# A change to a kernel

A Trainium2 kernel in Tile. Each change is traced through the code before it is run; then its result is given, and at the end why.

## The inputs

From the reference program:

~~~python
kernel_name = 'mk_perceiver_d2_seqx_r4_4dc64f'
~~~

The reference program's inputs, by name, type and shape:

~~~text
x: float32 [16, 64, 256]
ctx_1024: float32 [16, 1601, 256]
L0_xattn_Wq: float32 [256, 256]
L0_xattn_bq: float32 [256]
L0_xattn_Wk: float32 [256, 256]
L0_xattn_bk: float32 [256]
L0_xattn_Wv: float32 [256, 256]
L0_xattn_bv: float32 [256]
L0_attn_in_proj_w: float32 [1024, 256]
L0_attn_in_proj_b: float32 [1024]
L0_attn_conv_w: float32 [512, 1, 4]
L0_attn_conv_b: float32 [512]
L0_attn_x_proj_w: float32 [48, 512]
L0_attn_dt_proj_w: float32 [512, 16]
L0_attn_dt_proj_b: float32 [512]
L0_attn_A_log: float32 [512, 16]
L0_attn_D_param: float32 [512]
L0_attn_out_proj_w: float32 [256, 512]
L0_attn_out_proj_b: float32 [256]
L0_ffn_W_fc: float32 [1024, 256]
L0_ffn_W_proj: float32 [256, 1024]
L1_xattn_Wq: float32 [256, 256]
L1_xattn_bq: float32 [256]
L1_xattn_Wk: float32 [256, 256]
L1_xattn_bk: float32 [256]
L1_xattn_Wv: float32 [256, 256]
L1_xattn_bv: float32 [256]
L1_xattn_Wo: float32 [256, 256]
L1_xattn_bo: float32 [256]
L1_attn_Wq: float32 [256, 256]
L1_attn_bq: float32 [256]
L1_attn_Wk: float32 [256, 256]
L1_attn_bk: float32 [256]
L1_attn_Wv: float32 [256, 256]
L1_attn_bv: float32 [256]
L1_attn_Wo: float32 [256, 256]
L1_attn_bo: float32 [256]
L1_attn_Wtq: float32 [2, 256]
L1_attn_btq: float32 [2]
L1_attn_Wfq: float32 [256, 2]
L1_attn_bfq: float32 [256]
L1_ffn_gate_w: float32 [256, 8]
L1_ffn_gate_b: float32 [8]
L1_ffn_w1: float32 [8, 256, 256]
L1_ffn_b1: float32 [8, 256]
L1_ffn_w2: float32 [8, 256, 256]
L1_ffn_b2: float32 [8, 256]
~~~

## The kernel

This version passes the check below. Parts that the changes do not touch are left out, as marked.

~~~python
import math
from contextlib import ExitStack
import numpy as np
import concourse.bass as bass
import concourse.tile as tile
from concourse import mybir
from concourse.masks import make_identity
from concourse._compat import with_exitstack
F32 = mybir.dt.float32
BF16 = mybir.dt.bfloat16
I32 = mybir.dt.int32
AF = mybir.ActivationFunctionType
ALU = mybir.AluOpType
AX = mybir.AxisListType
PSUM = bass.MemoryType.PSUM
P = 128
B, L, D = 16, 64, 256
NT = B * L
KC = D // P
NQ = B // 4
LK = 1601
NKB = LK // P
KTAIL = LK - NKB * P
KCHUNKS = ((0, 4), (4, 7), (7, 10), (10, 13))
DIN = 512
NE = DIN // P
DST = 16
DTR = 16
DCONV = 4
DFF = 1024
NF = DFF // P
H, DH = 16, 16
NX = 8
EPS = 1e-5
NEG = -3.0e38
RSQRT_SEED = float(0x5F3759DF)
CX_BUFS, CT_BUFS = 10, 7
ON_CHIP = ((0, 1), (), (), ())
SPIKES_AT = (
    float.fromhex("0x1.f41c24p-3"),
    float.fromhex("0x1.db1abcp-2"),
    float.fromhex("0x1.5f53c4p-1"),
    float.fromhex("0x1.cfda18p-1"),
    float.fromhex("0x1.157f9cp+0"),
)
LOG1P_ROOTS = (
    (2.32173898, 0.65758749),
    (1.42477506, 1.64383487),
    (0.08227071, 1.80487547),
    (-1.00935637, 1.05171244),
)
LOG1P_K = 0.0052319779695178285 ** 0.125
class Group:
    def __init__(self, xs, q0, nq):
        self.q0, self.tiles = q0, xs[q0 : q0 + nq]
        self.nt = 2 * nq
        self.nb = 2 * self.nt
        self.t = self.nb * L
        self.b0 = 4 * q0
    def x(self, i):
        return self.tiles[i // 2][:, i % 2, :]
    def x2(self, i):
        return self.tiles[i // 2]
@with_exitstack
def kernel_body(ctx: ExitStack, tc: tile.TileContext, a: dict, out: bass.AP):
    nc = tc.nc
    cpool = ctx.enter_context(tc.tile_pool(name="const", bufs=1))
    ln_pool = {}
    stp = ctx.enter_context(tc.tile_pool(name="stat", bufs=4))
    drp = ctx.enter_context(
        tc.tile_pool(name="dram", bufs=2, space=bass.MemoryType.DRAM)
    )
    psm = ctx.enter_context(tc.tile_pool(name="psm", bufs=2, space=PSUM))
    class Lane:
        def __init__(self, name, banks, pool, bufs):
            self.name, self.banks, self.pool, self.bufs = name, banks, pool, bufs
            self.turn = 0
        def mm(self, shape=(P, 512)):
            self.turn = (self.turn + 1) % len(self.banks)
            tag = self.banks[self.turn]
            return psm.tile(
                list(shape), F32, tag=tag, name="mm", bufs=1 if tag in "eg" else 2
            )
        def t2(self, shape=(P, 512), dt=F32):
            return self.pool.tile(
                list(shape), dt, tag="t2" + self.name, name="t2", bufs=self.bufs
            )
        def small(self, shape, tag, dt=F32):
            return stp.tile(list(shape), dt, tag=self.name + tag, name=tag, bufs=2)
    lane = [None]
    def mm(shape=(P, 512)):
        return lane[0].mm(shape)
    def t2(shape=(P, 512)):
        return lane[0].t2(shape)
    def small(shape, tag, dt=F32):
        return lane[0].small(shape, tag, dt)
    def behind(ins, first):
        tc.add_manual_dep(
            ins.ins, first.ins.name,
            mybir.DependencyInfo(
                mybir.DependencyClass.NoSync, mybir.DependencyReason.DATA
            ),
            reason="issue order",
        )
    last_load = [None]
    def dma(out, in_):
        ins = nc.sync.dma_start(out=out, in_=in_)
        if last_load[0] is not None:
            behind(ins, last_load[0])
        last_load[0] = ins
    ident = cpool.tile([P, P], F32, name="ident")
    make_identity(nc, ident)
    identb = cpool.tile([P, P], BF16, name="identb")
    nc.vector.tensor_copy(identb, ident)
    eye64 = cpool.tile([P, L], F32, name="eye64")
    nc.vector.tensor_add(eye64, ident[:, 0:L], ident[:, L:P])
    halves = cpool.tile([P, P], F32, name="halves")
    nc.gpsimd.memset(halves, 0.0)
    nc.gpsimd.memset(halves[0:L, 0:L], 1.0)
    nc.gpsimd.memset(halves[L:P, L:P], 1.0)
    causal = cpool.tile([P, L], F32, name="causal")
# ... lines 122 to 132 left out
    cneg = cpool.tile([P, 8, L], BF16, name="cneg")
    nc.vector.tensor_scalar(
        cneg, causal.unsqueeze(1).to_broadcast([P, 8, L]), -1.0, -NEG, ALU.add, ALU.mult
    )
    hsel = cpool.tile([P, 4], F32, name="hsel")
    nc.vector.tensor_reduce(
        hsel,
        ident.rearrange("p (q s d) -> p s q d", s=4, d=DH),
        AX.XY,
        ALU.add,
    )
    edesc = cpool.tile([P, NX], F32, name="edesc")
    for e in range(NX):
        nc.gpsimd.memset(edesc[:, e : e + 1], float(NX - e))
    lpb = cpool.tile([P, len(LOG1P_ROOTS)], F32, name="lpb")
    for k, (re, _) in enumerate(LOG1P_ROOTS):
        nc.gpsimd.memset(lpb[:, k : k + 1], -LOG1P_K * re)
    xs = [cpool.tile([P, 2, D], F32, name=f"x{q}") for q in range(NQ)]
    def load_x(q):
        dma(out=xs[q], in_=a["x"].rearrange("(q i p) d -> q p i d", q=NQ, p=P)[q])
    def load(pool, name, shape, src):
        t = pool.tile(shape, F32, name=name)
        dma(out=t, in_=src)
        return t
    def load_w(pool, name):
        rows, cols = a[name].shape
        return load(
            pool, name, [P, rows // P, cols], a[name].rearrange("(c p) n -> p c n", p=P)
        )
    def load_row(pool, name):
        n = a[name].shape[0]
        return load(pool, name, [P, n], a[name].partition_broadcast(P))
    turn = [0]
    def evac(dst, src):
        turn[0] = (turn[0] + 1) % 3
        if turn[0] < 2:
            nc.scalar.copy(dst, src)
        else:
            nc.vector.tensor_copy(dst, src)
    def rsqrt(v, shape, tag):
        t = small(shape, tag + "i", I32)
        y = small(shape, tag + "y")
        w = small(shape, tag + "w")
        nc.vector.tensor_scalar(t, v.bitcast(I32), 1, None, ALU.logical_shift_right)
        nc.vector.tensor_scalar(y.bitcast(I32), t, -1.0, RSQRT_SEED, ALU.mult, ALU.add)
        for _ in range(3):
            nc.vector.scalar_tensor_tensor(w, y, -0.5, y, ALU.mult, ALU.mult)
            nc.vector.tensor_mul(w, w, v)
            nc.vector.scalar_tensor_tensor(y, w, 1.5, y, ALU.add, ALU.mult)
        return y
    def ht_tile(g, name):
        k = lane[0].name
        return ln_pool[k].tile(
            [P, KC, g.t], F32, tag=f"hT{k}", name=name, bufs=2
        )
    def layernorm(g):
        h = ln_pool[lane[0].name].tile(
# ... lines 190 to 197 left out
        ve = small([P, g.nt], "ve")
        nc.vector.tensor_scalar(ve, mv[:, :, 1], EPS, None, ALU.add)
        rstd = rsqrt(ve, [P, g.nt], "ln")
        for i in range(g.nt):
            nc.vector.tensor_scalar(
                h[:, i, :], g.x(i), mv[:, i, 0:1], rstd[:, i : i + 1],
                ALU.subtract, ALU.mult,
            )
        for c0 in range(0, KC, 4 // g.nt):
            nk = 4 // g.nt
            pt = mm()
            for c in range(nk):
                for j in range(g.nt):
                    k = c * g.nt + j
                    nc.tensor.transpose(
                        pt[:, k * P : (k + 1) * P],
                        h[:, j, (c0 + c) * P : (c0 + c + 1) * P],
                        ident,
                    )
            evac(hT[:, c0 : c0 + nk, :].rearrange("p c t -> p (c t)"), pt)
        return h, hT
    def add_row(g, row):
        for t in g.tiles:
            nc.gpsimd.tensor_add(t, t, rows(row, 2))
    def proj_T(w, src, oc, ps=None, first=None):
        nk = w.shape[1]
        if ps is None:
            ps = mm([P, src.shape[-1]])
        for kc in range(nk):
            ins = nc.tensor.matmul(
                ps, w[:, kc, oc * P : (oc + 1) * P], src[:, kc, :],
                start=(kc == 0), stop=(kc == nk - 1),
            )
            if first is not None:
                behind(ins, first)
        return ps
    def proj_tok(srcT, w, i):
        nk = w.shape[1]
        ps = mm([P, 2, D])
        for j in range(2):
            for kc in range(nk):
# ... lines 239 to 244 left out
                )
        return ps
    def rows(t, n):
        return t.unsqueeze(1).to_broadcast([P, n, t.shape[-1]])
    blocks = [(j, P if j < NKB else KTAIL) for j in range(NKB + 1)]
    def l0_cross_weights(wp):
        w = {}
        w["wqT"] = load_w(wp, "L0_xattn_WqT")
        w["wkT"] = load_w(wp, "L0_xattn_WkT")
        w["bq"] = load(wp, "L0_xattn_bq", [P, KC], a["L0_xattn_bq"])
        w["bk"] = load(wp, "L0_xattn_bk", [P, KC], a["L0_xattn_bk"])
        w["wv"] = load_w(wp, "L0_xattn_Wv")
        w["bv"] = load_row(wp, "L0_xattn_bv")
        return w
    def l0_cross_prep(wp, w):
        w["qk"] = wp.tile([P, KC, D], F32, name="wqk")
        for c in range(KC):
            ps = mm([P, D])
            for o in range(KC):
# ... lines 264 to 266 left out
                )
            evac(w["qk"][:, c, :], ps)
        ps = mm([P, 5])
        for c in range(KC):
# ... lines 271 to 282 left out
            nc.tensor.matmul(
                ps[:, 4:5], w["bq"][:, o : o + 1].to_broadcast([P, P]),
                w["bk"][:, o : o + 1], start=(o == 0), stop=(o == KC - 1),
            )
        w["qkb"] = wp.tile([P, 5], F32, name="qkb")
        nc.vector.tensor_copy(w["qkb"], ps)
    def l0_cross(g, w, cp, wide, on_chip):
        h, hT = layernorm(g)
        add_row(g, w["bv"])
        qkT = ht_tile(g, "qkT")
        ps = mm([P, KC, g.t])
        for c in range(KC):
            proj_T(w["qk"], hT, c, ps[:, c, :])
            nc.scalar.activation(
                qkT[:, c, :], ps[:, c, :], AF.Identity, bias=w["qkb"][:, c : c + 1]
            )
        ps = mm([P, g.nt])
        for i in range(g.nt):
            for kc in range(KC):
                nc.tensor.matmul(
                    ps[:, i : i + 1], hT[:, kc, i * P : (i + 1) * P],
                    w["qkb"][:, 2 + kc : 3 + kc],
                    start=(kc == 0), stop=(kc == KC - 1),
                )
        qb = small([P, g.nt], "qb")
        nc.vector.tensor_scalar(qb, ps, w["qkb"][:, 4:5], None, ALU.add)
        scale = 1.0 / math.sqrt(D)
        state = {}
        def scores(i, q):
            pair = [2 * i, 2 * i + 1]
            j0, j1 = KCHUNKS[q]
            wd = sum(n for _, n in blocks[j0:j1])
            nat, ctr = [], []
            for b in pair:
                if i not in on_chip:
                    t = cp.tile([P, KC, 512], F32, tag="cT", name="cT", bufs=CT_BUFS)
                    dma(
                        out=t[:, :, :wd],
                        in_=a["ctxT"][g.b0 + b].rearrange("(c p) k -> p c k", p=P)[
                            :, :, j0 * P : j0 * P + wd
                        ],
                    )
                    ctr.append(t)
            for b in pair:
                c = cp.tile([P, 4, D], F32, tag="cx", name="cx", bufs=CX_BUFS)
                jf = min(j1, NKB)
                dma(
                    out=c[:, 0 : jf - j0, :],
                    in_=a["ctx"][g.b0 + b, 0 : NKB * P, :].rearrange(
                        "(p j) d -> p j d", j=NKB
                    )[:, j0:jf, :],
                )
                if j1 > NKB:
                    dma(
                        out=c[:KTAIL, NKB - j0, :], in_=a["ctx"][g.b0 + b, NKB * P :, :]
                    )
                nat.append(c)
            if i in on_chip:
                for r in range(2):
                    t = cp.tile([P, KC, 512], F32, tag="cT", name="cT", bufs=CT_BUFS)
                    for kc in range(KC):
                        pt = psm.tile([P, 512], F32, tag="ht", name="ct")
                        for j, n in blocks[j0:j1]:
                            o = (j - j0) * P
                            nc.tensor.transpose(
                                pt[:, o : o + n],
                                nat[r][:n, j - j0, kc * P : (kc + 1) * P],
                                ident[:n, :n],
                            )
                        evac(t[:, kc, :wd], pt[:, :wd])
                    ctr.append(t)
            s_ps = mm()
            for kc in range(KC):
                for r, b in enumerate(pair):
                    nc.tensor.matmul(
                        s_ps[r * L : (r + 1) * L, :wd],
                        qkT[:, kc, b * L : (b + 1) * L],
                        ctr[r][:, kc, :wd],
                        start=(kc == 0), stop=(kc == KC - 1),
                    )
            mx = small([P, 1], "xmx")
            nc.vector.tensor_reduce(mx, s_ps[:, :wd], AX.X, ALU.max)
            if q > 0:
                nc.vector.tensor_max(mx, mx, state[i, "mx"])
            nb = small([P, 1], "xnb")
            nc.vector.scalar_tensor_tensor(
                nb, mx, qb[:, i : i + 1], qb[:, i : i + 1], ALU.add, ALU.subtract
            )
            nc.vector.tensor_scalar(nb, nb, -scale, None, ALU.mult)
            ssum = small([P, 1], "xsum")
            pr = wide.tile([P, 512], F32, tag="pr", name="pr", bufs=3)
            nc.scalar.activation(
                pr[:, :wd], s_ps[:, :wd], AF.Exp, bias=nb, scale=scale, accum_out=ssum
            )
            shrink = None
            if q > 0:
                shrink = small([P, 1], "xshr")
                nc.vector.tensor_sub(shrink, nb, state[i, "nb"])
                nc.scalar.activation(shrink, shrink, AF.Exp)
                nc.vector.scalar_tensor_tensor(
                    ssum, state[i, "sum"], shrink, ssum, ALU.mult, ALU.add
                )
            state[i, "mx"], state[i, "nb"], state[i, "sum"] = mx, nb, ssum
            return nat, pr, shrink
        def values(i, q, nat, pr, shrink):
            j0, j1 = KCHUNKS[q]
            pt = mm([P, 4, P])
            for j, n in blocks[j0:j1]:
                o = (j - j0) * P
                nc.tensor.transpose(pt[:n, j - j0, :], pr[:, o : o + n], ident)
            prT = wide.tile([P, 4, P], F32, tag="prT", name="prT", bufs=2)
            jf = min(j1, NKB)
            evac(prT[:, 0 : jf - j0, :], pt[:, 0 : jf - j0, :])
            if j1 > NKB:
                nc.scalar.copy(prT[:KTAIL, NKB - j0, :], pt[:KTAIL, NKB - j0, :])
            o_ps = mm([P, D])
            for j, n in blocks[j0:j1]:
                for r in range(2):
                    nc.tensor.matmul(
                        o_ps[r * L : (r + 1) * L, :],
                        prT[:n, j - j0, r * L : (r + 1) * L],
                        nat[r][:n, j - j0, :],
                        start=(j == j0), stop=(j == j1 - 1),
                    )
            if q == 0:
                state[i, "acc"] = wide.tile([P, D], F32, tag="acc", name="acc", bufs=2)
                nc.scalar.copy(state[i, "acc"], o_ps)
            else:
                acc = state[i, "acc"]
                nc.vector.scalar_tensor_tensor(acc, acc, shrink, o_ps, ALU.mult, ALU.add)
            if q == len(KCHUNKS) - 1:
                rs = small([P, 1], "xrs")
                nc.vector.reciprocal(rs, state[i, "sum"])
                nc.vector.tensor_scalar(acc, acc, rs, None, ALU.mult)
                t_ps = mm([P, KC, P])
                for kc in range(KC):
                    nc.tensor.transpose(
                        t_ps[:, kc, :], acc[:, kc * P : (kc + 1) * P], ident
                    )
                oT = t2([P, KC, P])
                evac(oT, t_ps)
                f_ps = mm([P, D])
                for kc in range(KC):
                    nc.tensor.matmul(
                        f_ps, oT[:, kc, :], w["wv"][:, kc, :],
                        start=(kc == 0), stop=(kc == KC - 1),
                    )
                nc.vector.tensor_add(g.x(i), g.x(i), f_ps)
        steps = [(i, q) for i in range(g.nt) for q in range(len(KCHUNKS))]
        ready = scores(*steps[0])
        for k, step in enumerate(steps):
            coming = scores(*steps[k + 1]) if k + 1 < len(steps) else None
            values(*step, *ready)
            ready = coming
    def l0_ssm_weights(wp):
        n = "L0_attn_"
        w = {}
        w["in_w"] = load_w(wp, n + "in_proj_wT")
        w["in_b"] = load(wp, "in_b", [P, 2 * NE], a[n + "in_proj_b"])
        w["conv_w"] = load(wp, "conv_w", [P, NE, DCONV], a[n + "conv_w"])
        w["conv_b"] = load(wp, "conv_b", [P, NE], a[n + "conv_b"])
        w["xp_w"] = load_w(wp, n + "x_proj_wT")
        w["dt_w"] = load(wp, "dt_w", [DTR, DIN], a[n + "dt_proj_wT"])
        w["dt_b"] = load(wp, "dt_b", [P, NE], a[n + "dt_proj_b"])
        w["A_log"] = load(wp, "A_log", [P, NE, DST], a[n + "A_log"])
        w["D"] = load(wp, "D", [P, NE], a[n + "D_param"])
        w["out_w"] = load_w(wp, n + "out_proj_wT")
        w["out_b"] = load_row(wp, n + "out_proj_b")
        return w
    def l0_ssm_prep(wp, w):
        w["am"] = wp.tile([P, NE, DST], F32, name="am")
        nc.scalar.activation(w["am"], w["A_log"], AF.Exp)
        nc.vector.tensor_scalar(w["am"], w["am"], -1.0, None, ALU.mult)
        for k in ("conv_w", "conv_b"):
            nc.vector.tensor_scalar(w[k], w[k], 0.5, None, ALU.mult)
        w["res_b"] = wp.tile([P, NE], F32, name="res_b")
        nc.vector.tensor_scalar(w["res_b"], w["in_b"][:, NE:], 0.5, None, ALU.mult)
        w["xpad"] = []
        for k in range(2):
            xp = wp.tile([P, 4, L + DCONV - 1], F32, name=f"xpad{k}")
            nc.gpsimd.memset(xp[:, :, 0 : DCONV - 1], 0.0)
            w["xpad"].append(xp)
    def l0_ssm_front(g, w, sp):
        h, hT = layernorm(g)
        add_row(g, w["out_b"])
        st = {"hT": hT}
        u = sp.tile([P, NE, g.t], F32, tag="u", name="u", bufs=2)
        delta = sp.tile([P, NE, g.t], F32, tag="delta", name="delta", bufs=2)
        yk = sp.tile([P, g.nt, DIN], F32, tag="yk", name="yk", bufs=2)
        st |= {"u": u, "delta": delta, "yk": yk}
        for c0 in range(0, NE, 2):
            ps = mm([P, 2, g.t])
            cv = t2([P, 2, g.nb, L])
            for k in range(2):
                c = c0 + k
                proj_T(w["in_w"], hT, c, ps[:, k, :])
                xp = w["xpad"][k]
                nc.scalar.activation(
                    xp[:, :, DCONV - 1 :], ps[:, k, :].rearrange("p (b l) -> p b l", l=L),
                    AF.Identity, bias=w["in_b"][:, c : c + 1],
                )
                nc.vector.tensor_scalar(
                    cv[:, k], xp[:, :, 0:L], w["conv_w"][:, c, 0:1],
                    w["conv_b"][:, c : c + 1], ALU.mult, ALU.add,
                )
                for j in range(1, DCONV):
                    nc.vector.scalar_tensor_tensor(
                        cv[:, k], xp[:, :, j : j + L], w["conv_w"][:, c, j : j + 1],
                        cv[:, k], ALU.mult, ALU.add,
                    )
            cvf = cv.rearrange("p c b l -> p c (b l)")
            th = t2([P, 2, g.t])
            nc.scalar.activation(th, cvf, AF.Tanh)
            nc.vector.scalar_tensor_tensor(
                u[:, c0 : c0 + 2, :], th, 1.0, cvf, ALU.add, ALU.mult
            )
        ps = mm([P, g.t])
        for kc in range(NE):
# ... lines 501 to 504 left out
        dbl = sp.tile([96, g.t], F32, tag="dbl", name="dbl", bufs=2)
        nc.scalar.copy(dbl, ps[0:96, :])
        b_rows = drp.tile([DST, g.t], F32, tag="b_rows", name="b_rows")
        nc.sync.dma_start(out=b_rows, in_=dbl[32 : 32 + DST, :])
        ct_ps = mm([P, g.nt, DST])
        for i in range(g.nt):
            nc.tensor.transpose(
                ct_ps[:, i, :], dbl[64 : 64 + DST, i * P : (i + 1) * P],
                ident[64 : 64 + DST, 64 : 64 + DST],
            )
        ct = sp.tile([P, g.nt, DST], F32, tag="ct", name="ct", bufs=2)
        nc.vector.tensor_copy(ct, ct_ps)
        st |= {"b_rows": b_rows, "ct": ct}
        for c0 in range(0, NE, 2):
            ps = mm([P, 2, g.t])
            rl, e = t2([P, 2, g.t]), t2([P, 2, g.t])
            for k in range(2):
                c = c0 + k
# ... lines 523 to 525 left out
                )
                bias = w["dt_b"][:, c : c + 1]
                nc.scalar.activation(rl[:, k, :], ps[:, k, :], AF.Relu, bias=bias)
                nc.scalar.activation(e[:, k, :], ps[:, k, :], AF.Abs, bias=bias)
            nc.scalar.activation(e, e, AF.Exp, scale=-1.0)
            acc = delta[:, c0 : c0 + 2, :]
            for k, (_, im) in enumerate(LOG1P_ROOTS):
                s = t2([P, 2, g.t])
                nc.scalar.activation(
                    s, e, AF.Square, scale=LOG1P_K, bias=lpb[:, k : k + 1]
                )
                nc.vector.scalar_tensor_tensor(
                    acc, s, (LOG1P_K * im) ** 2, acc if k else e, ALU.add, ALU.mult
                )
            nc.gpsimd.tensor_add(acc, acc, rl)
            ud = t2([P, 2, g.t])
            pt = mm([P, g.nt, 2, P])
            for k in range(2):
                c = c0 + k
                nc.scalar.activation(
                    ud[:, k, :], u[:, c, :], AF.Identity, scale=w["D"][:, c : c + 1]
                )
                for i in range(g.nt):
                    nc.tensor.transpose(
                        pt[:, i, k, :], ud[:, k, i * P : (i + 1) * P], ident
                    )
            nc.scalar.copy(
                yk[:, :, c0 * P : (c0 + 2) * P], pt.rearrange("p i k d -> p i (k d)")
            )
            nc.gpsimd.tensor_mul(u[:, c0 : c0 + 2, :], u[:, c0 : c0 + 2, :], acc)
        return st
    def l0_ssm_scan(g, w, sp, st):
        u, delta, yk, ct = st["u"], st["delta"], st["yk"], st["ct"]
        da_t = [psm.tile([P, 2, g.nb, L], F32, tag="da", name="da") for _ in range(2)]
        for t in da_t:
            nc.vector.memset(t[:, :, :, 0:1], 0.0)
        for n in range(DST):
            if n % 2 == 0:
                bn = sp.tile([P, 2, g.t], F32, tag="bn", name="bn", bufs=3)
# ... lines 565 to 568 left out
            for c0 in range(0, NE, 2):
                da = da_t[c0 // 2]
                for k in range(2):
                    nc.scalar.activation(
                        da[:, k, :, 1:],
                        delta[:, c0 + k, :].rearrange("p (b l) -> p b l", l=L)[:, :, 1:],
                        AF.Exp, scale=w["am"][:, c0 + k, n : n + 1],
                    )
                db = sp.tile([P, 2, g.t], F32, tag="db", name="db", bufs=3)
# ... lines 578 to 581 left out
                hc = sp.tile([P, 2, g.t], F32, tag="hs", name="hs", bufs=5)
                nc.vector.tensor_tensor_scan(
                    hc.rearrange("p c t -> p (c t)"), da.rearrange("p c b l -> p (c b l)"),
                    db.rearrange("p c t -> p (c t)"), 0.0, ALU.mult, ALU.add,
                )
                hs.append(hc)
            for i in range(g.nt):
                pt = psm.tile([P, NE, P], F32, tag="ht", name="ht")
                for c in range(NE):
                    tr = nc.tensor.transpose(
                        pt[:, c, :], hs[c // 2][:, c % 2, i * P : (i + 1) * P], ident
                    )
                nc.vector.scalar_tensor_tensor(
# ... lines 595 to 622 left out
    def l0_ffn(g, w, gp):
        h, hT = layernorm(g)
        f = gp.tile([P, NF, g.t], F32, tag="big" + lane[0].name, name="f")
# ... lines 626 to 642 left out
    def l1_cross_prep(w, wp):
        ps = mm([P, D])
        for c in range(KC):
            nc.tensor.matmul(
                ps, w["bv"][:, c : c + 1].to_broadcast([P, P]), w["wo"][:, c, :],
                start=(c == 0), stop=(c == KC - 1),
            )
        nc.vector.tensor_add(w["bo"], w["bo"], ps)
# ... lines 651 to 666 left out
    def l1_cross_keys(g, w, gp):
        cT = ht_tile(g, "c64T")
# ... lines 669 to 673 left out
        big = gp.tile(
# ... lines 675 to 690 left out
        wv = w["wv"].rearrange("p c (j h d) -> p c h j d", h=2, d=DH)
        for b0 in range(0, g.nb, 4):
# ... lines 693 to 705 left out
    def l1_cross(g, w, gp, kv):
# ... lines 707 to 712 left out
        for i in range(g.nt):
# ... lines 714 to 733 left out
            for s_ps in s_all:
# ... lines 735 to 744 left out
                pT = gp.tile([P, 4, P], F32, tag="pT" + lane[0].name, name="pT", bufs=2)
# ... lines 746 to 777 left out
    def l1_self_prep(w, wp):
        w["wrep"] = wp.tile([P, KC, 2, L], F32, name="wrep")
        nc.vector.tensor_copy(
            w["wrep"], w["wtq"].unsqueeze(3).to_broadcast([P, KC, 2, L])
        )
        w["f3"] = w["fq"]
        nc.vector.scalar_tensor_tensor(
            w["f3"], w["fq"], 0.1, w["bo3"], ALU.mult, ALU.add
        )
    def l1_self(g, w, gp):
        h, hT = layernorm(g)
        big = gp.tile([P, 9 * g.t], F32, tag="big" + lane[0].name, name="sa")
        used = [0]
        spots = {}
        def gt(shape, name, spot=None):
            n = math.prod(shape[1:])
            if spot is None:
                spots[name] = used[0]
                used[0] += n
            o = spots[spot or name]
            letters = "abcd"[: len(shape) - 1]
            return big[:, o : o + n].rearrange(
                f"p ({' '.join(letters)}) -> p {' '.join(letters)}",
                **dict(zip(letters, shape[1:])),
            )
# ... lines 803 to 837 left out
        def batch_sum(src, tag):
            s = small([P, g.nt], tag)
            nc.vector.tensor_reduce(s, src, AX.X, ALU.add)
            ps = mm([P, g.nt])
            nc.tensor.matmul(ps, halves, s, start=True, stop=True)
            return ps
# ... lines 844 to 883 left out
        pt = mm([P, g.nt, P])
# ... lines 885 to 897 left out
        for i in range(0, g.nt, 2):
            nc.vector.tensor_add(
                v[:, i : i + 2, :], proj_tok(hT, w["wv"], i), rows(w["bv"], 2)
            )
        s_ps = mm(bshp)
        for i in range(g.nt):
            for c in range(KC):
                for r in range(2):
                    tok = slice((2 * i + r) * L, (2 * i + r + 1) * L)
                    nc.tensor.matmul(
                        s_ps[r * L : (r + 1) * L, i, :], qT[:, c, tok], kT[:, c, tok],
                        start=(c == 0), stop=(c == KC - 1),
                    )
        sm = gt(bshp, "sm2")
        nc.vector.scalar_tensor_tensor(
            sm, s_ps, 1.0 / math.sqrt(D), dist, ALU.mult, ALU.add
        )
        mx = small([P, g.nt], "smx")
        nc.vector.tensor_reduce(mx, sm, AX.X, ALU.max)
        nc.vector.tensor_sub(sm, sm, mx.unsqueeze(2).to_broadcast(bshp))
        nc.scalar.activation(sm, sm, AF.Exp)
        su = small([P, g.nt], "ssu")
        nc.vector.tensor_reduce(su, sm, AX.X, ALU.add)
        rs = small([P, g.nt], "srs")
        nc.vector.reciprocal(rs, su)
        pb = gt([P, g.nt, P], "pb", "sq")
        nc.gpsimd.memset(pb, 0.0)
        for r in range(2):
            hf = slice(r * L, (r + 1) * L)
            nc.vector.tensor_mul(
                pb[hf, :, hf], sm[hf], rs[hf].unsqueeze(2).to_broadcast([L, g.nt, L])
            )
        pt = mm([P, g.nt, P])
        for j in range(g.nt):
            nc.tensor.transpose(pt[:, j, :], pb[:, j, :], ident)
        pbT = gt([P, g.nt, P], "pbT", "diff")
        nc.scalar.copy(pbT, pt)
        cxT = gt([P, KC, g.t], "cxT", "qT2")
        nk = 512 // g.t
        for c0 in range(0, KC, nk):
            ps = mm([P, nk, g.t])
            for c in range(nk):
                for i in range(g.nt):
# ... lines 941 to 944 left out
                    )
            evac(cxT[:, c0 : c0 + nk, :], ps)
        for i in range(0, g.nt, 2):
            nc.gpsimd.tensor_add(g.x2(i), g.x2(i), h[:, i : i + 2, :])
# ... lines 949 to 957 left out
    def l1_moe(g, w, mp):
# ... lines 959 to 970 left out
        def first_best(src, tag):
            m = small([P, g.nt], "m" + tag)
            nc.vector.tensor_reduce(m, src, AX.X, ALU.max)
            oh = small(shp, "oh" + tag)
            nc.vector.tensor_tensor(
                oh, src, m.unsqueeze(2).to_broadcast(shp), ALU.is_equal
            )
            nc.vector.tensor_mul(oh, oh, ed)
            nc.vector.tensor_reduce(m, oh, AX.X, ALU.max)
            nc.vector.tensor_tensor(
                oh, ed, m.unsqueeze(2).to_broadcast(shp), ALU.is_equal
            )
            return oh
        oh1 = first_best(s, "1")
        s2 = small(shp, "s2")
        nc.vector.scalar_tensor_tensor(s2, oh1, NEG, s, ALU.mult, ALU.add)
        oh2 = first_best(s2, "2")
        comb = small(shp, "comb")
        nc.vector.tensor_add(comb, oh1, oh2)
        nc.vector.tensor_mul(comb, comb, s)
        cbT = mp.tile([NX, g.nt, P], F32, tag="cbT", name="cbT", bufs=1)
        pt = mm([P, g.nt, P])
        for j in range(g.nt):
            nc.tensor.transpose(pt[:NX, j, :], comb[:, j, :], ident)
        nc.scalar.copy(cbT, pt[:NX])
        for i in range(0, g.nt, 2):
            ps = mm([P, 2, D])
# ... lines 998 to 1002 left out
        for e in range(NX):
            he = mp.tile([P, KC, g.t], F32, tag="he", name="he", bufs=2)
            for oc in range(KC):
                nc.scalar.activation(
                    he[:, oc, :], proj_T(w["w1"][:, e], hT, oc), AF.Relu,
                    bias=w["b1"][:, e * KC + oc : e * KC + oc + 1],
                )
            for i in range(0, g.nt, 2):
                ps = proj_tok(he, w["w2"][:, e], i)
                for j in range(2):
                    nc.vector.scalar_tensor_tensor(
                        g.x(i + j), ps[:, j, :], comb[:, i + j, e : e + 1],
                        g.x(i + j), ALU.mult, ALU.add,
                    )
        for k, t in enumerate(g.tiles):
            dma(
                out=out.rearrange("(q i p) d -> q p i d", q=NQ, p=P)[g.q0 + k], in_=t
            )
    def late_weights():
        late = ctx.enter_context(tc.tile_pool(name="late", bufs=1, side="right"))
        wf = {"fc": load_w(late, "L0_ffn_W_fcT"), "proj": load_w(late, "L0_ffn_W_projT")}
        n = "L1_xattn_"
        wc = {k: load_w(late, f"{n}W{k[1:]}T") for k in ("wq", "wqs", "wk", "wks", "wv", "wo")}
        wc |= {k: load(late, n + k, [P, KC], a[n + k]) for k in ("bq", "bqs", "bk", "bks", "bv")}
        wc["bo"] = load_row(late, n + "bo")
        wc |= {k: load(late, k, [P, L], a["rope_" + k]) for k in ("cosq", "sinq", "cosk", "sink")}
        l1_cross_prep(wc, late)
        n = "L1_attn_"
        wa = {k: load_w(late, f"{n}W{k[1]}T") for k in ("wq", "wk", "wv", "wo")}
        wa |= {k: load(late, n + k, [P, KC], a[n + k]) for k in ("bq", "bk")}
        wa["bv"] = load_row(late, n + "bv")
        wa["wtq"] = load_w(late, n + "WtqT")
        wa["btq"] = load_row(late, n + "btq")
        wa["fq"] = late.tile([3, D], F32, name="fq")
        dma(out=wa["fq"][0:2, :], in_=a[n + "WfqT"])
        dma(out=wa["fq"][2:3, :], in_=a[n + "bfq"])
        wa["bo3"] = late.tile([3, D], F32, name="bo3")
        nc.gpsimd.memset(wa["bo3"], 0.0)
        dma(out=wa["bo3"][2:3, :], in_=a[n + "bo"])
        l1_self_prep(wa, late)
        return wf, wc, wa
    gq = [Group(xs, q, 1) for q in range(NQ)]
    w0 = ctx.enter_context(tc.tile_pool(name="w0", bufs=1))
    right = ExitStack()
    wxp = right.enter_context(tc.tile_pool(name="wx", bufs=1, side="right"))
    cp = right.enter_context(tc.tile_pool(name="cx", bufs=1, side="right"))
    wide = right.enter_context(tc.tile_pool(name="wide", bufs=2, side="right"))
    left = ExitStack()
    sp = left.enter_context(tc.tile_pool(name="ssm", bufs=1))
    front = Lane("f", ("f", "f", "e"), wide, 2)
    before = Lane("p", ("g",), sp, 6)
    after = Lane("a", ("ht",), sp, 3)
    ln_pool |= {"f": wide, "p": sp}
    lane[0] = front
    load_x(0)
    wx = l0_cross_weights(wxp)
    l0_cross_prep(wxp, wx)
    for q in range(1, NQ):
        load_x(q)
    for q in range(NQ):
        lane[0] = front
        l0_cross(gq[q], wx, cp, wide, ON_CHIP[q])
        if q == 0:
            ws = l0_ssm_weights(w0)
            l0_ssm_prep(w0, ws)
        if q == NQ - 1:
            right.close()
            wf, wc, wa = late_weights()
        lane[0] = before
        st = l0_ssm_front(gq[q], ws, sp)
        l0_ssm_scan(gq[q], ws, sp, st)
        lane[0] = after
        l0_ssm_back(gq[q], ws, st)
    gp = ctx.enter_context(tc.tile_pool(name="grp", bufs=1, side="right"))
    ln_pool["0"] = ln_pool["1"] = gp
    lanes = [Lane("0", ("f",), gp, 3), Lane("1", ("e", "g"), gp, 3)]
    def layers(q):
        lane[0] = lanes[q % 2]
        l0_ffn(gq[q], wf, gp)
        kv = l1_cross_keys(gq[q], wc, gp)
        l1_cross(gq[q], wc, gp, kv)
        l1_self(gq[q], wa, gp)
# ... lines 1085 to 1087 left out
    moe = ctx.enter_context(tc.tile_pool(name="moe", bufs=1))
# ... lines 1089 to 1096 left out
    for k in ("w1", "w2"):
        wm[k] = load(
            moe, k, [P, NX, KC, D], a[n + k].rearrange("e (c p) n -> p e c n", p=P)
        )
    last = Lane("m", ("ht", "da"), moe, 4)
    for q in (0, 1):
        lane[0] = last
# ... lines 1104 to 1109 left out
def _columns(v):
    v = v.reshape((v.shape[0] // P, P) + v.shape[1:])
    return v.swapaxes(0, 1)
def _arrange(i):
    ctx = i["ctx_1024"]
    n = {"x": i["x"].reshape(NT, D), "ctx": ctx}
    perm = np.concatenate(
        [np.arange(NKB * P).reshape(P, NKB).T.reshape(-1), np.arange(NKB * P, LK)]
    )
    n["ctxT"] = ctx[:, perm, :].transpose(0, 2, 1)
    n["c64T"] = ctx[:, :L, :].reshape(NT, D).T
    n["L0_xattn_Wv"] = i["L0_xattn_Wv"]
    n["L0_xattn_WqT"] = i["L0_xattn_Wq"].T
# ... lines 1123 to 1151 left out
    )
    ang = np.arange(L).astype(np.float32)[None, :] * inv[np.arange(P) % half][:, None]
    sign = np.where(np.arange(P) % DH < half, -1.0, 1.0).astype(np.float32)[:, None]
    cos = np.cos(ang).astype(np.float32)
    sin = np.sin(ang).astype(np.float32) * sign
    for k, s in (("q", DH ** -0.5), ("k", 1.0)):
        n["rope_cos" + k] = cos * np.float32(s)
        n["rope_sin" + k] = sin * np.float32(s)
    return {k: np.ascontiguousarray(v) for k, v in n.items()}
def kernel(**inputs):
    import concourse.bacc as bacc
# ... lines 1163 to 1166 left out
    for name, v in given.items():
        arrays[f"in_{name}"] = v
        aps[name] = nc.dram_tensor(
            f"in_{name}", v.shape, mybir.dt.from_np(v.dtype), kind="ExternalInput"
        ).ap()
    out = nc.dram_tensor("out_0", (NT, D), F32, kind="ExternalOutput").ap()
    with tile.TileContext(nc, schedule_with_timeline_sim=True) as tc:
        kernel_body(tc, aps, out)
    r = run_bass_kernel_spmd(nc, [arrays], core_ids=[0])
    return r.results[0]["out_0"].reshape(B, L, D)
~~~

## The check

Each version is built for the chip and then run in the instruction-level simulator with its race detector on. The run must end, and the outputs must be finite and agree with the reference within bounds. A version can fail by a data race, a semaphore race, a deadlock, NaN or inf, wrong values, a read of memory that it has not written, or a refusal by the build. The simulator fills memory that was never written with NaN and refuses most reads of bytes that still belong to an earlier tile. Tile gives a tile its slot at its first write; tiles of one tag take their slots in the order in which the code first writes them, while other ready work may be reordered; a deadlock over slots is found when the kernel is built. The race detector takes semaphore waits and drains, with what follows from them, as order. Queue order serves between TensorE's matmuls and transposes, except in the row-tile case below; on another engine it does not order a compute instruction's write after an earlier compute instruction's read, whatever the distance. It also counts as data races, when nothing orders them, two engines on one PSUM bank and 32-partition quadrant, reads included; two matmuls from different row tiles of one tiling mode into one bank and quadrant; and two Pool instructions in which different Q7 cores both read or both write the same 16 partitions, the cores being counted from each operand's start partition. A wait on an engine's compute instruction covers its earlier compute instructions. Most reads of SBUF or PSUM bytes last written under another tensor's name are refused, padding included.

## Change 1, to the kernel above

~~~diff
--- before.py
+++ after.py
@@ -307,38 +307,51 @@
         qb = small([P, g.nt], "qb")
         nc.vector.tensor_scalar(qb, ps, w["qkb"][:, 4:5], None, ALU.add)
         scale = 1.0 / math.sqrt(D)
-        state = {}
-        def scores(i, q):
-            pair = [2 * i, 2 * i + 1]
-            j0, j1 = KCHUNKS[q]
-            wd = sum(n for _, n in blocks[j0:j1])
-            nat, ctr = [], []
-            for b in pair:
-                if i not in on_chip:
-                    t = cp.tile([P, KC, 512], F32, tag="cT", name="cT", bufs=CT_BUFS)
+        nch = len(KCHUNKS)
+        def width(q):
+            return sum(n for _, n in blocks[slice(*KCHUNKS[q])])
+        def load_keys(i):
+            pair = (2 * i, 2 * i + 1)
+            ctr, nat = {}, {}
+            if i not in on_chip:
+                for q in range(nch):
+                    j0, wd = KCHUNKS[q][0], width(q)
+                    for r, b in enumerate(pair):
+                        t = cp.tile([P, KC, 512], F32, tag="cT", name="cT", bufs=CT_BUFS)
+                        dma(
+                            out=t[:, :, :wd],
+                            in_=a["ctxT"][g.b0 + b].rearrange("(c p) k -> p c k", p=P)[
+                                :, :, j0 * P : j0 * P + wd
+                            ],
+                        )
+                        ctr[q, r] = t
+            for q in range(nch):
+                j0, j1 = KCHUNKS[q]
+                jf = min(j1, NKB)
+                for r, b in enumerate(pair):
+                    c = cp.tile([P, 4, D], F32, tag="cx", name="cx", bufs=CX_BUFS)
                     dma(
-                        out=t[:, :, :wd],
-                        in_=a["ctxT"][g.b0 + b].rearrange("(c p) k -> p c k", p=P)[
-                            :, :, j0 * P : j0 * P + wd
-                        ],
-                    )
-                    ctr.append(t)
-            for b in pair:
-                c = cp.tile([P, 4, D], F32, tag="cx", name="cx", bufs=CX_BUFS)
-                jf = min(j1, NKB)
-                dma(
-                    out=c[:, 0 : jf - j0, :],
-                    in_=a["ctx"][g.b0 + b, 0 : NKB * P, :].rearrange(
-                        "(p j) d -> p j d", j=NKB
-                    )[:, j0:jf, :],
-                )
-                if j1 > NKB:
-                    dma(
-                        out=c[:KTAIL, NKB - j0, :], in_=a["ctx"][g.b0 + b, NKB * P :, :]
-                    )
-                nat.append(c)
-            if i in on_chip:
+                        out=c[:, 0 : jf - j0, :],
+                        in_=a["ctx"][g.b0 + b, 0 : NKB * P, :].rearrange(
+                            "(p j) d -> p j d", j=NKB
+                        )[:, j0:jf, :],
+                    )
+                    if j1 > NKB:
+                        dma(
+                            out=c[:KTAIL, NKB - j0, :],
+                            in_=a["ctx"][g.b0 + b, NKB * P :, :],
+                        )
+                    nat[q, r] = c
+            return ctr, nat
+        def scores(i, ctr, nat):
+            pr = wide.tile([P, LK], F32, tag="pr", name="pr", bufs=2)
+            mq = small([P, nch], "xmq")
+            for q in range(nch):
+                j0, j1 = KCHUNKS[q]
+                wd = width(q)
                 for r in range(2):
+                    if i not in on_chip:
+                        continue
                     t = cp.tile([P, KC, 512], F32, tag="cT", name="cT", bufs=CT_BUFS)
                     for kc in range(KC):
                         pt = psm.tile([P, 512], F32, tag="ht", name="ct")
@@ -346,94 +359,79 @@
                             o = (j - j0) * P
                             nc.tensor.transpose(
                                 pt[:, o : o + n],
-                                nat[r][:n, j - j0, kc * P : (kc + 1) * P],
+                                nat[q, r][:n, j - j0, kc * P : (kc + 1) * P],
                                 ident[:n, :n],
                             )
                         evac(t[:, kc, :wd], pt[:, :wd])
-                    ctr.append(t)
-            s_ps = mm()
-            for kc in range(KC):
-                for r, b in enumerate(pair):
-                    nc.tensor.matmul(
-                        s_ps[r * L : (r + 1) * L, :wd],
-                        qkT[:, kc, b * L : (b + 1) * L],
-                        ctr[r][:, kc, :wd],
-                        start=(kc == 0), stop=(kc == KC - 1),
-                    )
-            mx = small([P, 1], "xmx")
-            nc.vector.tensor_reduce(mx, s_ps[:, :wd], AX.X, ALU.max)
-            if q > 0:
-                nc.vector.tensor_max(mx, mx, state[i, "mx"])
+                    ctr[q, r] = t
+                s_ps = mm()
+                for kc in range(KC):
+                    for r in range(2):
+                        b = 2 * i + r
+                        nc.tensor.matmul(
+                            s_ps[r * L : (r + 1) * L, :wd],
+                            qkT[:, kc, b * L : (b + 1) * L],
+                            ctr[q, r][:, kc, :wd],
+                            start=(kc == 0), stop=(kc == KC - 1),
+                        )
+                nc.vector.tensor_scalar(
+                    pr[:, j0 * P : j0 * P + wd], s_ps[:, :wd], qb[:, i : i + 1], None,
+                    ALU.add, ALU.max, accum_out=mq[:, q : q + 1],
+                )
             nb = small([P, 1], "xnb")
-            nc.vector.scalar_tensor_tensor(
-                nb, mx, qb[:, i : i + 1], qb[:, i : i + 1], ALU.add, ALU.subtract
-            )
+            nc.vector.tensor_reduce(nb, mq, AX.X, ALU.max)
             nc.vector.tensor_scalar(nb, nb, -scale, None, ALU.mult)
             ssum = small([P, 1], "xsum")
-            pr = wide.tile([P, 512], F32, tag="pr", name="pr", bufs=3)
-            nc.scalar.activation(
-                pr[:, :wd], s_ps[:, :wd], AF.Exp, bias=nb, scale=scale, accum_out=ssum
-            )
-            shrink = None
-            if q > 0:
-                shrink = small([P, 1], "xshr")
-                nc.vector.tensor_sub(shrink, nb, state[i, "nb"])
-                nc.scalar.activation(shrink, shrink, AF.Exp)
-                nc.vector.scalar_tensor_tensor(
-                    ssum, state[i, "sum"], shrink, ssum, ALU.mult, ALU.add
-                )
-            state[i, "mx"], state[i, "nb"], state[i, "sum"] = mx, nb, ssum
-            return nat, pr, shrink
-        def values(i, q, nat, pr, shrink):
-            j0, j1 = KCHUNKS[q]
-            pt = mm([P, 4, P])
-            for j, n in blocks[j0:j1]:
-                o = (j - j0) * P
-                nc.tensor.transpose(pt[:n, j - j0, :], pr[:, o : o + n], ident)
-            prT = wide.tile([P, 4, P], F32, tag="prT", name="prT", bufs=2)
-            jf = min(j1, NKB)
-            evac(prT[:, 0 : jf - j0, :], pt[:, 0 : jf - j0, :])
-            if j1 > NKB:
-                nc.scalar.copy(prT[:KTAIL, NKB - j0, :], pt[:KTAIL, NKB - j0, :])
-            o_ps = mm([P, D])
-            for j, n in blocks[j0:j1]:
-                for r in range(2):
-                    nc.tensor.matmul(
-                        o_ps[r * L : (r + 1) * L, :],
-                        prT[:n, j - j0, r * L : (r + 1) * L],
-                        nat[r][:n, j - j0, :],
-                        start=(j == j0), stop=(j == j1 - 1),
-                    )
-            if q == 0:
-                state[i, "acc"] = wide.tile([P, D], F32, tag="acc", name="acc", bufs=2)
-                nc.scalar.copy(state[i, "acc"], o_ps)
-            else:
-                acc = state[i, "acc"]
-                nc.vector.scalar_tensor_tensor(acc, acc, shrink, o_ps, ALU.mult, ALU.add)
-            if q == len(KCHUNKS) - 1:
-                rs = small([P, 1], "xrs")
-                nc.vector.reciprocal(rs, state[i, "sum"])
-                nc.vector.tensor_scalar(acc, acc, rs, None, ALU.mult)
-                t_ps = mm([P, KC, P])
-                for kc in range(KC):
+            nc.scalar.activation(pr, pr, AF.Exp, bias=nb, scale=scale, accum_out=ssum)
+            rs = small([P, 1], "xrs")
+            nc.vector.reciprocal(rs, ssum)
+            return pr, rs
+        def values(i, nat, pr, rs):
+            o_ps = psm.tile([P, D], F32, tag="e", name="o", bufs=1)
+            for q in range(nch):
+                j0, j1 = KCHUNKS[q]
+                pt = mm([P, 4, P])
+                for j, n in blocks[j0:j1]:
                     nc.tensor.transpose(
-                        t_ps[:, kc, :], acc[:, kc * P : (kc + 1) * P], ident
-                    )
-                oT = t2([P, KC, P])
-                evac(oT, t_ps)
-                f_ps = mm([P, D])
-                for kc in range(KC):
-                    nc.tensor.matmul(
-                        f_ps, oT[:, kc, :], w["wv"][:, kc, :],
-                        start=(kc == 0), stop=(kc == KC - 1),
-                    )
-                nc.vector.tensor_add(g.x(i), g.x(i), f_ps)
-        steps = [(i, q) for i in range(g.nt) for q in range(len(KCHUNKS))]
-        ready = scores(*steps[0])
-        for k, step in enumerate(steps):
-            coming = scores(*steps[k + 1]) if k + 1 < len(steps) else None
-            values(*step, *ready)
-            ready = coming
+                        pt[:n, j - j0, :], pr[:, j * P : j * P + n], ident
+                    )
+                prT = wide.tile([P, 4, P], F32, tag="prT", name="prT", bufs=2)
+                jf = min(j1, NKB)
+                nc.scalar.copy(prT[:, 0 : jf - j0, :], pt[:, 0 : jf - j0, :])
+                if j1 > NKB:
+                    nc.scalar.copy(prT[:KTAIL, NKB - j0, :], pt[:KTAIL, NKB - j0, :])
+                for j, n in blocks[j0:j1]:
+                    for r in range(2):
+                        nc.tensor.matmul(
+                            o_ps[r * L : (r + 1) * L, :],
+                            prT[:n, j - j0, r * L : (r + 1) * L],
+                            nat[q, r][:n, j - j0, :],
+                            start=(j == 0), stop=(j == NKB),
+                        )
+            o = t2([P, D])
+            nc.scalar.activation(o, o_ps, AF.Identity, scale=rs)
+            t_ps = mm([P, KC, P])
+            for kc in range(KC):
+                nc.tensor.transpose(t_ps[:, kc, :], o[:, kc * P : (kc + 1) * P], ident)
+            oT = t2([P, KC, P])
+            nc.scalar.copy(oT, t_ps)
+            f_ps = mm([P, D])
+            for kc in range(KC):
+                nc.tensor.matmul(
+                    f_ps, oT[:, kc, :], w["wv"][:, kc, :],
+                    start=(kc == 0), stop=(kc == KC - 1),
+                )
+            nc.vector.tensor_add(g.x(i), g.x(i), f_ps)
+        keys = load_keys(0)
+        ready = scores(0, *keys)
+        for i in range(g.nt):
+            nat = keys[1]
+            if i + 1 < g.nt:
+                keys = load_keys(i + 1)
+                coming = scores(i + 1, *keys)
+            values(i, nat, *ready)
+            if i + 1 < g.nt:
+                ready = coming
     def l0_ssm_weights(wp):
         n = "L0_attn_"
         w = {}
@@ -1049,8 +1047,8 @@
     wide = right.enter_context(tc.tile_pool(name="wide", bufs=2, side="right"))
     left = ExitStack()
     sp = left.enter_context(tc.tile_pool(name="ssm", bufs=1))
-    front = Lane("f", ("f", "f", "e"), wide, 2)
-    before = Lane("p", ("g",), sp, 6)
+    front = Lane("f", ("f",), wide, 2)
+    before = Lane("p", ("g",), sp, 5)
     after = Lane("a", ("ht",), sp, 3)
     ln_pool |= {"f": wide, "p": sp}
     lane[0] = front
~~~

### Trace

1. Diff, in order.
- Hunk 1a: `state` goes. `nch` = 4 and `width(q)` appear. `load_keys(i)` loads up to 8 cT tiles (tag "cT", `CT_BUFS` 7), then 8 cx tiles (tag "cx", `CX_BUFS` 10).
- Hunk 1b: `scores(i, ctr, nat)` handles a whole pair in one call: `pr` is [P, 1601] with bufs=2, `mq` is [P, 4], four `s_ps` come from `mm()`, and on-chip transposes go through tag "ht".
- Hunk 2: `tensor_scalar` with add, max and `accum_out`; one Exp over the whole `pr`; `rs`. `values` accumulates in one `o_ps` (tag "e", bufs=1), with four `pt` from `mm()`, four `prT`, then `t2` and `f_ps`. The driver calls `load_keys(i+1)` and `scores(i+1)` before `values(i)`.
- Hunk 3: the front lane has only bank "f"; `before` has 5 t2 buffers.

2. Widths. `KCHUNKS` gives blocks 4, 3, 3, 3. LK = 1601, NKB = 12, KTAIL = 65. Widths are 512, 384, 384, 256+65 = 321, which add to 1601. Starts are 0, 512, 896, 1280, so the last chunk ends at 1601. The four writes of `pr[:, j0 * P : j0 * P + wd]` cover every byte that `nc.scalar.activation(pr, pr, ...)` reads. Nothing unwritten is read.

3. Is the softmax the same? `pr` = s + qb and `mq[:, q]` = the chunk's maximum of it, with `ALU.max` as the reducing operation. `nb` = -scale·max, and Exp computes exp(scale·(s+qb) - scale·max). The factor of qb cancels on division by the sum. `rs` scales `o_ps` per partition as the activation's `scale`. Mathematically this equals the rescaled form. Operands: one PSUM input, fp32, an SBUF pointer scalar and SBUF outputs, all legal for VectorE.

4. PSUM accumulation in `o_ps`. Start is at `j == 0`, stop at `j == NKB`, with 13 blocks. The two r halves write partitions 0-63 and 64-127, which are different quadrants. The Trainium skill, PSUM page, states that a first matmul clears bits over its bank on the quadrants written, so neither half clears the other. The intervening `pt` transposes are in tag "f", other banks. Nothing else in the front lane takes "e" now. Banks: f 2, e 1, g 1, ht 2, da 2 = 8. This closes.

5. Last block: `prT[:KTAIL, NKB - j0, :]` is written by its own copy from `pt[:KTAIL, ...]`, and the matmul reads `[:n]` with n = 65. `c[:KTAIL, 3-1...]` has NKB - j0 = 2, and its DMA writes those 65 rows. Rows 65 and up are not read.

6. cT slots off chip (groups 1 to 3). `load_keys(0)` writes 8 cT tiles with 7 slots. The eighth load, (q=3, r=1), waits for the release of (0,0), whose only readers are the matmuls of scores q=0. Those need cT loads 0 and 1 and a slot of "f". The cx loads queue behind the eighth by the `behind` chain, yet the q=0 scores do not read cx. So the queue moves. For i=1, `scores(1)` reads only cT tiles, and the cT loads of i=1 precede its cx loads in the chain, so no cx slot is needed. Off chip, the order is satisfiable.

7. cx slots in group 0. `ON_CHIP[0]` = (0, 1) and g.nt = 2, so both pairs are on chip. `load_keys(0)`: 8 cx tiles in slots 1-8. `scores(0)`: transposes from `nat[q, r]` into "ht", evac to cT; the cT of q=0 is released by its matmuls, so the 8 cT tiles pass through 7 slots. `pr`(0) and `rs`(0) become ready.

8. Trip i=0 of the driver: `keys = load_keys(1)` writes 8 more cx tiles. Two of them, (q=0, r=0) and (q=0, r=1), get slots 9 and 10. The third, (q=1, r=0), needs an old one to be released. Who reads the old tiles last? `nat[q, r][:n, j - j0, :]` in `values(0, ...)`. So cx(1)[1,0] waits for the matmuls of values(0), q=0.

9. Can values(0), q=0, run before scores(1) is complete? It needs `prT`, which copies from `pt = mm([P, 4, P])`. Front is now `Lane("f", ("f",), wide, 2)`, so `mm` gives tag "f" with 2 slots. Code order of the "f" tiles: scores(0) s_ps ×4, scores(1) s_ps ×4, then values(0) pt. Tiles of one tag are first written in code order, so `pt` of values(0) cannot be written before `s_ps` of scores(1) for q = 0, 1, 2, 3.

10. What does scores(1), q=1, need? Its `s_ps` is first written by matmuls reading `ctr[1, r]`, which on chip is the evac of transposes of `nat[1, r]`: exactly the third and fourth cx tiles of pair 1. The cycle is: cx(1)[1,0] load → slot released by values(0) q=0 matmuls → `prT` → `pt` in tag "f" → after `s_ps` of scores(1) q=1 → `ctr[1, 0]` → cx(1)[1,0] load.

11. Does another slot break it? cx tiles live at that point: 8 of pair 0, all still to be read by `values(0)`, and 2 of pair 1, also read by `values(1)`. All 10 are held. Earlier cx tiles do not exist, since group 0 is first. Two "f" slots do not help, since the constraint is the order of first writes. Sixteen cx tiles would be needed before the first release, against 10. The old driver ran one chunk ahead: 2 steps × 2 = 4 cx tiles live, so 10 was ample.

12. The other places. `pr`, two slots: pair 1 takes the second while pair 0 holds the first; fine. `xnb`, `xsum`, `xrs`, `xmq`: 2 each, at most two live. The `before` lane with 5: in `l0_ssm_front`, `rl` and `e` stay live while each `s` is released after its VectorE read, so three slots rotate; `ud` takes a freed one. Space: `pr` goes from 3·2048 = 6144 to 2·6404 = 12808 bytes, `acc` drops 2048 and t2 drops 2048, for a net growth near 2.5 KiB; the total cannot be formed from the printed lines. Left out: parts of `layernorm`, `l0_ssm_front`, `l0_ssm_scan` and `l0_ssm_back`; the cycle uses none of them.

13. Weighing. Values, PSUM groups and operands hold. The cycle in steps 8 to 10 lies wholly in printed lines, in the first group, and no reordering of other ready work escapes it. It would be found when the kernel is built. A lack of SBUF space is the only rival and is merely possible. The forecast is a deadlock over the cx slots and tag "f".

Verdict before the run: it deadlocks (chance of passing: 5 in 100).

### Result

The version deadlocked.

~~~text
DeadlockException: Deadlock detected!
Tile da_1725 (needed by I-1727, InstMemset from kernel.py::559) is waiting for a slot of tag 'da' (without tag= or offset=, a tile's tag is its name) of pool 'psm' (bufs=2); all of that tag's slots are held by da_809, da_810.
Tile cx_354 (needed by I-355, InstDMACopy from kernel.py::107) is waiting for a slot of tag 'cx' (without tag= or offset=, a tile's tag is its name) of pool 'cx' (bufs=10); all of that tag's slots are held by cx_207, cx_209, cx_211, cx_213, cx_215, cx_217, cx_219, cx_222, cx_350, cx_352.
Tile h_2175 (needed by I-2200, InstTensorScalarPtr from kernel.py::202) is waiting for a slot of tag 'lnhf' of pool 'wide' (bufs=1); all of that tag's slots are held by h_1259.
If the tiles on a line above must be live at the same time, raise bufs= for their tag or give some of them another tag.
  line 1171, in kernel: with tile.TileContext(nc, schedule_with_timeline_sim=True) as tc:
~~~

## Trying a fix

Steps 8 to 10 found it: `cx_354` is the third tile of pair 1, and the ten holders are pair 0's eight, `cx_207` to `cx_222`, plus `cx_350` and `cx_352`. On-chip scores need `values(i)` ordered first; reordering needs no extra space, unlike sixteen buffers.

~~~diff
--- before.py
+++ after.py
@@ -429,8 +429,9 @@
             if i + 1 < g.nt:
                 keys = load_keys(i + 1)
-                coming = scores(i + 1, *keys)
+                if i + 1 not in on_chip:
+                    coming = scores(i + 1, *keys)
             values(i, nat, *ready)
             if i + 1 < g.nt:
-                ready = coming
+                ready = scores(i + 1, *keys) if i + 1 in on_chip else coming
     def l0_ssm_weights(wp):
         n = "L0_attn_"
~~~

In group 0, `values(0)` now takes its "f" tiles before `scores(1)`, so its matmuls release pair 0's cx slots without needing pair 1. Off chip, `scores(1)` still comes first and needs only cT loads, which precede the blocked cx loads. Whole-pair softmax stays, with no new tile. The remaining risks are an SBUF total that the printed lines cannot give, with the wider `pr`, and a fault in left-out lines that the deadlock hid. Chance of passing: 82 in 100.

The patched version passed the check.

The run confirms that putting `values(i)` before on-chip `scores(i + 1, *keys)` ends the deadlock, and that the rest of change 1 passes with it; the patched version was not run on a chip. The patch cures the fault and keeps the whole-pair softmax. It gives up, in group 0, the issue of pair 1's scores ahead of pair 0's values. Raising `CX_BUFS` to 16 is another place, if SBUF has room.

## Why change 1 failed

The deciding rule is that tiles of one tag are first written in code order, so a later pair's scores placed first in tag "f" must be able to write their last "f" tile for the first time before the earlier pair's values can write theirs. It comes from the stated rules of the check. Before the change, the driver ran one chunk ahead and at most 4 cx tiles had to be live, well within `CX_BUFS`.

On a chip. The build stops while the instructions are being ordered, so no program exists and nothing reaches a chip.

The trace in hindsight. The forecast was right, by the real cause. Steps 8 to 10 decided it and hold, and the ten holders in the message match step 11's count. Recounted: widths 512, 384, 384, 321 sum to 1601; banks 2+1+1+2+2 = 8; `pr` goes from 6144 to 12808 bytes; net growth over the terms that step 12 names is 2568 bytes, before padding. The pass of the patched version, which leaves every buffer count as it was, settles the SBUF doubt of step 12, the values of step 3, the accumulation of step 4 and the off-chip order of step 6, as far as the check reaches. Step 11's sixteen is one too many: the last `s_ps` of `scores(1)` is first written by a matmul that reads `ctr[3, 0]` alone, so by the stated rules fifteen cx tiles must be held before `values(0)` can start; against 10 the cycle is the same. In step 3, `qb` cancels already in the exponent, because the maximum in `nb` contains it; the sum has no factor of it left. No deciding step rested on left-out lines.

To carry over. When a change moves a pipeline from one chunk ahead to one whole pair ahead, count the tiles that the earlier pair still holds together with those that the later pair's scores need before the earlier pair's values may first write their shared PSUM tag, and compare that count (here 8 + 7 = 15, or 8 + 8 = 16 for the whole of both pairs) with the slots (here 10), separately for each path such as `on_chip`.
